# Banded attention, batch norm and a product-key expert feed-forward layer

A Trainium2 kernel in Tile, and a series of changes to it. Each change is traced through the code, then its result is given.

The first part runs layer norm, banded multi-head attention and projection for 16 images, with q and k split into three bf16 pieces. It then layer-normalises the sums, writes them transposed to DRAM as `xT` and gathers batch-norm statistics. The second part loops over 64 blocks of 128 tokens: it scales with `scale`, scores product keys, takes the top eight per head, softmaxes them, and turns the choices into one-hot rows and weighted columns, whose products weight the experts that `down`, `gelu` and `up` evaluate. In that part the wrappers `pe`, `dve`, `act` and `pool` keep each engine's instructions in code order, and Tile adds the semaphore waits between engines. Most SBUF tags there have two slots, and the PSUM pools `ps_w`, `ps_u`, `ps_x` and `ps_t` together take eight banks.

## The inputs

The reference program's inputs, by name, type and shape:

~~~text
L0_attn_x: float32 [16, 512, 128]
L0_attn_w_qkv: float32 [384, 128]
L0_attn_w_proj: float32 [128, 128]
L0_ffn_gamma: float32 [128]
L0_ffn_beta: float32 [128]
L0_ffn_w_q: float32 [2048, 128]
L0_ffn_keys: float32 [8, 32, 2, 128]
L0_ffn_key_in: float32 [1024, 128]
L0_ffn_key_out: float32 [1024, 128]
~~~

## The kernel

This version passes the check below.

~~~python
import math
from contextlib import ExitStack
from itertools import chain
import concourse.bass as bass
import concourse.tile as tile
from concourse import mybir
from concourse._compat import with_exitstack
from concourse.masks import make_identity
F32 = mybir.dt.float32
BF16 = mybir.dt.bfloat16
I32 = mybir.dt.int32
U32 = mybir.dt.uint32
U8 = mybir.dt.uint8
AF = mybir.ActivationFunctionType
ALU = mybir.AluOpType
AX = mybir.AxisListType
PSUM = bass.MemoryType.PSUM
P = 128
EPS = 1e-5
MASKED = 1e9
HIGHEST = 3.4028234663852886e38
LOWEST = -HIGHEST
def bc(ap, axis, n):
    ap = ap.unsqueeze(axis)
    shape = list(ap.shape)
    shape[axis] = n
    return ap.to_broadcast(shape)
def together(*steps):
    steps = list(steps)
    while steps:
        steps = [s for s in steps if next(s, steps) is not steps]
@with_exitstack
def kernel_body(
    ctx: ExitStack,
    tc: tile.TileContext,
    x: bass.AP,
    w_qkv: bass.AP,
    w_proj: bass.AP,
    gamma: bass.AP,
    beta: bass.AP,
    w_q: bass.AP,
    keys: bass.AP,
    key_in: bass.AP,
    key_out: bass.AP,
    out: bass.AP,
):
    nc = tc.nc
    B, T, D = x.shape
    NH = 16
    DK = D // NH
    NQ = T // P
    NG = NH // 4
    H, NK = keys.shape[0], keys.shape[1]
    NE = NK * NK
    NBLK = NE // P
    TOPK = 8
    CH = 4
    NCH = B // CH
    const = ctx.enter_context(tc.tile_pool(name="const", bufs=1))
    keep = ctx.enter_context(tc.tile_pool(name="keep", bufs=1))
    w_qkv_sb = const.tile([P, 3, D], F32, name="w_qkv_sb")
    nc.scalar.dma_start(w_qkv_sb, w_qkv.rearrange("(c o) d -> o c d", o=P))
    w_proj_sb = const.tile([P, D], F32, name="w_proj_sb")
    nc.scalar.dma_start(w_proj_sb, w_proj)
    xs = []
    for b in range(B):
        t = keep.tile([P, NQ, D], F32, name=f"x_{b}")
        nc.sync.dma_start(t, x[b].rearrange("(t p) d -> p t d", p=P))
        xs.append(t)
    ahead = ctx.enter_context(tc.tile_pool(name="ahead", bufs=2))
    gb = const.tile([P, 2], F32, name="gb")
    nc.scalar.dma_start(gb[:, 0:1], gamma.unsqueeze(1))
    nc.scalar.dma_start(gb[:, 1:2], beta.unsqueeze(1))
    NP, NC = P // 2, NE // (P // 2)
    key_out_sb = const.tile([P, NC, D], F32, name="key_out_sb")
    ident = const.tile([P, P], F32, name="ident")
    make_identity(nc, ident)
    ident_bf = const.tile([P, P], BF16, name="ident_bf")
    nc.vector.tensor_copy(ident_bf, ident)
    eps = const.tile([P, 1], F32, name="eps")
    nc.gpsimd.memset(eps, EPS)
    one = const.tile([P, 1], F32, name="one")
    nc.gpsimd.memset(one, 1.0)
    band_f = const.tile([P, 3, P], F32, name="band_f")
    nc.gpsimd.memset(band_f, 0.0)
    for i, sign in ((0, 1), (2, -1)):
        nc.gpsimd.affine_select(
            out=band_f[:, i], in_=band_f[:, i], compare_op=ALU.is_ge, fill=-MASKED,
            base=0, pattern=[[sign, P]], channel_multiplier=-sign,
        )
    band = const.tile([P, 3, P], BF16, name="band")
    nc.vector.tensor_copy(band, band_f)
    def counted(shape, pattern, dtype, name, base=0):
        t_i = const.tile([P] + shape, I32, name=f"{name}_i")
        nc.gpsimd.iota(t_i, pattern=pattern, base=base, channel_multiplier=0)
        if dtype == I32:
            return t_i
        t = const.tile([P] + shape, dtype, name=name)
        nc.vector.tensor_copy(t, t_i)
        return t
    nums_p = counted([NP], [[NC, NP]], F32, "nums_p")
    nums_c = counted([NC], [[1, NC]], F32, "nums_c")
    less_nums = const.tile([P, NP], BF16, name="less_nums")
    nc.vector.tensor_scalar_mul(less_nums, nums_p, -1.0)
    wqT = const.tile([P, D], F32, name="wqT")
    wkT = const.tile([P, D], F32, name="wkT")
    wvT = const.tile([P, D], F32, name="wvT")
    wprojT = const.tile([P, D], F32, name="wprojT")
    key_inT = const.tile([P, NC, NP], F32, name="key_inT")
    wsim = const.tile([P, H * 2 * NK], F32, name="wsim")
    xts = {}
    def load(b):
        xts[b] = ahead.tile([P, T], F32, tag="xt", name=f"xt_{b}")
        nc.sync.dma_start(xts[b], xT[b])
    far = ctx.enter_context(tc.tile_pool(name="far", bufs=1, space=bass.MemoryType.DRAM))
    xT = [far.tile([P, T], F32, name=f"xT_{b}") for b in range(B)]
    bn_st = keep.tile([P, B, 6], F32, name="bn_st")
    out_v = out.rearrange("b (t p) d -> b p t d", p=P)
    with ExitStack() as at:
        ln = at.enter_context(tc.tile_pool(name="ln", bufs=2))
        fix = at.enter_context(tc.tile_pool(name="fix", bufs=1))
        w2 = at.enter_context(tc.tile_pool(name="w2", bufs=2))
        w3 = at.enter_context(tc.tile_pool(name="w3", bufs=3))
        dr = at.enter_context(tc.tile_pool(name="dr", bufs=2, space=bass.MemoryType.DRAM))
        ps_s = at.enter_context(tc.tile_pool(name="ps_s", bufs=3, space=PSUM))
        ps_e = at.enter_context(tc.tile_pool(name="ps_e", bufs=3, space=PSUM))
        ps_o = at.enter_context(tc.tile_pool(name="ps_o", bufs=1, space=PSUM))
        ps_m = at.enter_context(tc.tile_pool(name="ps_m", bufs=1, space=PSUM))
        pw = at.enter_context(tc.tile_pool(name="pw", bufs=2))
        def mm(*args, **kw):
            tc.keep_in_program_order(nc.tensor.matmul(*args, **kw))
        def tr(out, in_, eye):
            tc.keep_in_program_order(nc.tensor.transpose(out, in_, eye))
        wt_ps = ps_e.tile([P, T], F32, tag="e", name="wt_ps")
        for c in range(3):
            tr(wt_ps[:, c * P : (c + 1) * P], w_qkv_sb[:, c], ident)
        tr(wt_ps[:, 3 * P :], w_proj_sb, ident)
        for c, w in enumerate((wqT, wkT, wvT, wprojT)):
            nc.vector.tensor_copy(w, wt_ps[:, c * P : (c + 1) * P])
        def weights_of_experts():
            for v in range(2):
                nc.sync.dma_start(
                    key_out_sb[v * NP : v * NP + NP], key_out.rearrange("(p c) d -> p c d", c=NC)
                )
            loads = [
                (f"key_in_{i}", key_in[4 * P * i : 4 * P * i + 4 * P].rearrange("(c p) d -> p c d", p=P))
                for i in range(2)
            ]
            loads.append(("keys", keys.rearrange("(c a) k p d -> (a k) c (p d)", c=2)))
            loads += [
                (f"w_q_{i}", w_q[4 * P * i : 4 * P * i + 4 * P].rearrange("(c k) d -> k c d", k=P))
                for i in range(4)
            ]
            raw = {}
            def fetch(i):
                if i < len(loads):
                    name, src = loads[i]
                    raw[i] = pw.tile([P, 4, D], F32, tag="raw", name=name)
                    dst = raw[i]
                    if name == "keys":
                        dst = dst.rearrange("q (c p) d -> q c (p d)", p=2)
                    nc.sync.dma_start(dst, src)
            fetch(0)
            fetch(1)
            yield
            yield
            yield
            keysT = fix.tile([P, 2, 2, P], F32, name="keysT")
            for i in range(len(loads)):
                w = raw.pop(i)
                ps = ps_m.tile([P, 4, P], F32, tag="m", name=f"prep_ps_{i}")
                if i < 3:
                    for c in range(4):
                        tr(ps[:, c], w[:, c], ident)
                else:
                    for c in range(4):
                        s, h = divmod(4 * (i - 3) + c, H)
                        mm(
                            ps[:, c, 0:NK], lhsT=w[:, c],
                            rhs=keysT[:, h // 4, s, (h % 4) * NK : (h % 4 + 1) * NK],
                            start=True, stop=True,
                        )
                if i < 2:
                    nc.scalar.copy(
                        key_inT[:, :, NP // 2 * i : NP // 2 * i + NP // 2],
                        ps.rearrange("d k (p c) -> d c (k p)", c=NC),
                    )
                elif i == 2:
                    nc.scalar.copy(keysT.rearrange("p c s k -> p (c s) k"), ps)
                else:
                    s, h = divmod(4 * (i - 3), H)
                    nc.scalar.copy(
                        wsim.rearrange("p (h s k) -> p h s k", s=2, k=NK)[:, h : h + 4, s],
                        ps[:, :, 0:NK],
                    )
                fetch(i + 2)
                yield
                yield
        VW = 32
        vaug = [fix.tile([P, NQ, NH, VW], F32, name=f"vaug_{i}") for i in range(3)]
        NR = 96
        zeros = fix.tile([P, T], BF16, name="zeros")
        nc.gpsimd.memset(zeros, 0.0)
        masked = fix.tile([P, 3 * P], BF16, name="masked")
        NU, NBUF = B * NG, 6
        qst = [fix.tile([P, 4, T], BF16, name=f"qst_{i}") for i in range(NBUF)]
        kst = [fix.tile([P, 4, T], BF16, name=f"kst_{i}") for i in range(NBUF)]
        def clear(i):
            nc.gpsimd.memset(qst[i].bitcast(F32), 0.0)
            nc.gpsimd.memset(kst[i].bitcast(I32), 0x3F803F80)
        clear(0)
        clear(1)
        pieced, attns, norms = {}, {}, {}
        tops, probs, outs = {}, {}, {}
        def ln_stats(bs, name, into):
            n = len(bs) * NQ
            mv = ln.tile([P, CH * NQ, 2], F32, tag=f"mv{name}", name=f"mv{name}_{bs[0]}", bufs=3)
            for i in range(n):
                st = ln.tile([P, 6], F32, tag="st", name=f"st{name}_{bs[0]}_{i}", bufs=4)
                nc.vector.bn_stats(st, xs[bs[i // NQ]][:, i % NQ])
                nc.vector.bn_aggr(mv[:, i], st)
                if i % NQ == NQ - 1:
                    yield
            rstd = ln.tile([P, CH * NQ], F32, tag=f"rs{name}", name=f"rs{name}_{bs[0]}", bufs=3)
            nc.scalar.activation(rstd[:, 0:n], mv[:, 0:n, 1], AF.Sqrt, bias=eps)
            nc.vector.reciprocal(rstd[:, 0:n], rstd[:, 0:n])
            for i, b in enumerate(bs):
                into[b] = mv[:, i * NQ : i * NQ + NQ], rstd[:, i * NQ : i * NQ + NQ]
            yield
        def normalised_T(b, mv, rstd, dst, tag):
            xn = w2.tile([P, NQ, D], F32, tag="xn", name=f"{tag}_{b}")
            for t in range(NQ):
                nc.gpsimd.tensor_scalar(
                    xn[:, t], xs[b][:, t], mv[:, t, 0:1], rstd[:, t : t + 1],
                    ALU.subtract, ALU.mult,
                )
                if t % 2:
                    yield
            ps = ps_m.tile([P, NQ, P], F32, tag="m", name=f"{tag}_ps_{b}")
            for t in range(NQ):
                tr(ps[:, t], xn[:, t], ident)
            nc.scalar.copy(dst, ps.rearrange("p t q -> p (t q)"))
            yield
        def pieces(full, dst, n):
            rest = w2.tile([P, T], F32, tag="rest", name=f"rest_{n}")
            nc.gpsimd.tensor_copy(dst[:, 0], full)
            yield
            nc.gpsimd.tensor_tensor(rest, full, dst[:, 0], ALU.subtract)
            yield
            nc.gpsimd.tensor_copy(dst[:, 1], rest)
            yield
            nc.gpsimd.tensor_tensor(dst[:, 2], rest, dst[:, 1], ALU.subtract)
            yield
        def prepare(b):
            xnT = w2.tile([P, T], F32, tag="xnT", name=f"xnT_{b}")
            yield from normalised_T(b, *norms.pop(b), xnT, "xn")
            for what, w in (("q", wqT), ("k", wkT)):
                ps = ps_m.tile([P, T], F32, tag="m", name=f"{what}_ps_{b}")
                mm(ps, lhsT=w, rhs=xnT, start=True, stop=True)
                full = w2.tile([P, T], F32, tag="full", name=f"{what}f_{b}")
                nc.scalar.mul(full, ps, 1.0 / math.sqrt(DK) if what == "q" else 1.0)
                yield
                pc = w2.tile([P, 3, T], BF16, tag="pc", name=f"{what}p_{b}")
                yield from pieces(full, pc, f"{what}_{b}")
                via = dr.tile([3, P, T], BF16, tag=f"{what}v", name=f"{what}v_{b}")
                nc.sync.dma_start(via.rearrange("s c t -> c s t"), pc)
                pieced[what, b] = via
            va = vaug[b % 3]
            if b < 3:
                nc.gpsimd.memset(va, 0.0)
                nc.gpsimd.memset(va[:, :, :, DK : DK + 1], 1.0)
            v_ps = ps_m.tile([P, NQ, NH, DK], F32, tag="m", name=f"v_ps_{b}")
            for t in range(NQ):
                mm(
                    v_ps[:, t].rearrange("p h k -> p (h k)"),
                    lhsT=xnT[:, t * P : (t + 1) * P], rhs=wvT, start=True, stop=True,
                )
            nc.scalar.copy(va[:, :, :, 0:DK], v_ps)
            yield
        def lay(n):
            b, g = divmod(n, NG)
            if 2 <= n < NBUF:
                clear(n)
            for what, st in (("q", qst[n % NBUF]), ("k", kst[n % NBUF])):
                src = pieced[what, b].rearrange("s (h d) t -> s d h t", d=DK)
                for i in range(3):
                    for j in range(3):
                        r = (3 * i + j) * DK
                        nc.sync.dma_start(
                            st[r : r + DK], src[i if what == "q" else j, :, 4 * g : 4 * g + 4]
                        )
            nc.sync.dma_start(qst[n % NBUF][NR : NR + 3], bc(zeros[0:3], 1, 4))
        def near(t):
            return [u for u in (t - 1, t, t + 1) if 0 <= u < NQ]
        def greatest(n, t):
            q, k = qst[n % NBUF], kst[n % NBUF]
            if t == 0:
                tops[n] = w2.tile([P, NQ, 4], F32, tag="mx", name=f"mx_{n}")
            us = near(t)
            k0, w = us[0] * P, len(us) * P
            from_u = P if t == 0 else 0
            for h in range(4):
                s_ps = ps_s.tile([P, 3, P], F32, tag="s", name=f"s_ps_{n}_{t}_{h}")
                s = s_ps.rearrange("p u k -> p (u k)")[:, 0:w]
                mm(
                    s, lhsT=q[:, h, t * P : (t + 1) * P], rhs=k[:, h, k0 : k0 + w],
                    start=True, stop=True,
                )
                nc.vector.tensor_tensor_reduce(
                    masked[:, 0:w], s, band.rearrange("p u k -> p (u k)")[:, from_u : from_u + w],
                    1.0, LOWEST, ALU.add, ALU.max, tops[n][:, t, h : h + 1],
                )
                yield
        def greatest_pieces(n):
            top = tops.pop(n)
            mp = w2.tile([P, NQ, 3, 4], BF16, tag="mp", name=f"mp_{n}")
            rest = w2.tile([P, NQ, 4], F32, tag="mr", name=f"mr_{n}")
            nc.gpsimd.tensor_scalar_mul(rest, top, -1.0)
            nc.gpsimd.tensor_copy(mp[:, :, 0], rest)
            nc.gpsimd.tensor_tensor(rest, rest, mp[:, :, 0], ALU.subtract)
            nc.gpsimd.tensor_copy(mp[:, :, 1], rest)
            nc.gpsimd.tensor_tensor(mp[:, :, 2], rest, mp[:, :, 1], ALU.subtract)
            tops[n] = mp
        def greatest_rows(n):
            mp = tops.pop(n)
            mT_ps = ps_m.tile([12, NQ, P], BF16, tag="m", name=f"mT_ps_{n}")
            for t in range(NQ):
                tr(mT_ps[:, t], mp[:, t].rearrange("p s h -> p (s h)"), ident_bf)
            mT = w2.tile([12, T], BF16, tag="mT", name=f"mT_{n}")
            nc.scalar.copy(mT, mT_ps.rearrange("r t q -> r (t q)"))
            for i in range(3):
                nc.sync.dma_start(qst[n % NBUF][NR + i : NR + i + 1], mT[4 * i : 4 * i + 4])
        def exponentials(n, u):
            q, k = qst[n % NBUF], kst[n % NBUF]
            ts = near(u)
            q0, w = ts[0] * P, len(ts) * P
            pT = w3.tile([P, 4, 3 * P], F32, tag="pT", name=f"pT_{n}_{u}")
            for h in range(4):
                e_ps = ps_e.tile([P, T], F32, tag="e", name=f"e_ps_{n}_{u}_{h}")
                mm(
                    e_ps[:, 0:w], lhsT=k[:, h, u * P : (u + 1) * P], rhs=q[:, h, q0 : q0 + w],
                    start=True, stop=True,
                )
                nc.scalar.activation(pT[:, h, 0:w], e_ps[:, 0:w], AF.Exp)
                if h % 2:
                    yield
            for t in ts:
                if t != u:
                    side = pT[:, :, (t - ts[0]) * P : (t - ts[0] + 1) * P]
                    sign = 1 if t < u else -1
                    nc.gpsimd.affine_select(
                        out=side, in_=side, compare_op=ALU.is_ge, fill=0.0, base=0,
                        pattern=[[0, 4], [sign, P]], channel_multiplier=-sign,
                    )
            probs[n, u] = pT
        def weigh(n, u):
            b, g = divmod(n, NG)
            ts = near(u)
            q0, w = ts[0] * P, len(ts) * P
            pT = probs.pop((n, u))
            if u == 0:
                outs[n] = ps_o.tile([P, T], F32, tag="o", name=f"o_ps_{n}")
            for j in range(4):
                mm(
                    outs[n][32 * j : 32 * j + 32, q0 : q0 + w], lhsT=vaug[b % 3][:, u, 4 * g + j],
                    rhs=pT[:, j, 0:w], start=u == 0, stop=u == NQ - 1, skip_group_check=True,
                )
            if u == NQ - 1:
                oT = w2.tile([P, T], F32, tag="oT", name=f"oT_{n}")
                nc.scalar.copy(oT, outs[n])
                outs[n] = oT
        def divide(n):
            b, g = divmod(n, NG)
            oT = outs.pop(n)
            if g == 0:
                attns[b] = w2.tile([P, NQ, NH, DK], F32, tag="attn", name=f"attn_{b}")
            t_ps = ps_m.tile([P, NQ, 4, VW], F32, tag="m", name=f"t_ps_{n}")
            for t in range(NQ):
                tr(t_ps[:, t].rearrange("p j k -> p (j k)"), oT[:, t * P : (t + 1) * P], ident)
            rec = w2.tile([P, NQ, 4], F32, tag="rec", name=f"rec_{n}")
            nc.vector.reciprocal(rec, t_ps[:, :, :, DK])
            nc.vector.tensor_tensor(
                attns[b][:, :, 4 * g : 4 * g + 4], t_ps[:, :, :, 0:DK], bc(rec, 3, DK), ALU.mult
            )
        def project(b):
            attn = attns.pop(b)
            a_ps = ps_m.tile([P, NQ, P], F32, tag="m", name=f"a_ps_{b}")
            for t in range(NQ):
                tr(a_ps[:, t], attn[:, t].rearrange("p h k -> p (h k)"), ident)
            aT = w2.tile([P, T], F32, tag="aT", name=f"aT_{b}")
            nc.scalar.copy(aT, a_ps.rearrange("p t q -> p (t q)"))
            yield
            y_ps = ps_m.tile([P, NQ, D], F32, tag="m", name=f"y_ps_{b}")
            for t in range(NQ):
                mm(y_ps[:, t], lhsT=aT[:, t * P : (t + 1) * P], rhs=wprojT, start=True, stop=True)
            nc.vector.tensor_add(xs[b], y_ps, xs[b])
        def second_norm(bs):
            into = {}
            yield from ln_stats(bs, "b", into)
            for b in bs:
                t = w2.tile([P, T], F32, tag="xiT", name=f"xiT_{b}")
                yield from normalised_T(b, *into[b], t, "xi")
                nc.vector.bn_stats(bn_st[:, b], t)
                nc.sync.dma_start(xT[b], t)
        AHEAD, LAID, LATE = 2, 4, 2
        for _ in ln_stats([0], "a", norms):
            pass
        preparing, beside, ending = iter(()), iter(()), iter(())
        for s in range(-2 * NG * NQ, (NU + 1) * NQ):
            n, u = divmod(s, NQ)
            b, g = divmod(n, NG)
            if g == u == 0 and b + 2 < B:
                preparing = prepare(b + 2)
            if g == u == 0 and b == -2:
                beside = chain(ln_stats([1], "a", norms), ln_stats([2, 3], "a", norms))
            if g == 2 and u == 0 and b == 0:
                beside = chain(beside, weights_of_experts())
            if u == 0 and g == 1 and b >= 0 and b % CH == 1 and b // CH + 1 < NCH:
                c = b // CH + 1
                beside = chain(beside, ln_stats(range(c * CH, c * CH + CH), "a", norms))
            if u == 0 and g == 2 and b % CH == 0 and b >= CH:
                beside = chain(beside, second_norm(range(b - CH, b)))
            if u == 0 and g == 1 and b == B - 1:
                beside = chain(beside, second_norm(range(B - CH, B - 1)))
                load(0)
                load(1)
            tops_of = greatest(n + AHEAD, u) if 0 <= n + AHEAD < NU else iter(())
            probs_of = exponentials(n, u) if 0 <= n < NU else iter(())
            next(tops_of, None)
            next(probs_of, None)
            next(tops_of, None)
            if 0 <= s - LATE < NU * NQ:
                weigh(*divmod(s - LATE, NQ))
            together(tops_of, probs_of)
            if u == 0 and 0 <= n + AHEAD - 1 < NU:
                greatest_pieces(n + AHEAD - 1)
            if u == 1 and 0 <= n + AHEAD - 1 < NU:
                greatest_rows(n + AHEAD - 1)
            if u == 2 and 0 <= n - 1 < NU:
                divide(n - 1)
                if n % NG == 0:
                    ending = project(n // NG - 1)
            elif u != 1:
                next(ending, None)
            next(preparing, None)
            if g == NG - 1 and u == NQ - 1:
                for _ in preparing:
                    pass
            next(beside, None)
            if u == NQ - 1 and 0 <= n + LAID < NU:
                lay(n + LAID)
        for _ in ending:
            pass
        for _ in chain(beside, second_norm([B - 1])):
            pass
    bn_mv = const.tile([P, 2], F32, name="bn_mv")
    nc.vector.bn_aggr(bn_mv, bn_st.rearrange("p b s -> p (b s)"))
    bn_a = const.tile([P, 1], F32, name="bn_a")
    nc.scalar.activation(bn_a, bn_mv[:, 1:2], AF.Sqrt, bias=eps)
    nc.vector.reciprocal(bn_a, bn_a)
    nc.vector.tensor_mul(bn_a, bn_a, gb[:, 0:1])
    b2 = ctx.enter_context(tc.tile_pool(name="b2", bufs=2))
    fix = ctx.enter_context(tc.tile_pool(name="fix_cols", bufs=1))
    ps_w = ctx.enter_context(tc.tile_pool(name="ps_w", bufs=2, space=PSUM))
    ps_u = ctx.enter_context(tc.tile_pool(name="ps_u", bufs=1, space=PSUM))
    ps_x = ctx.enter_context(tc.tile_pool(name="ps_x", bufs=3, space=PSUM))
    ps_t = ctx.enter_context(tc.tile_pool(name="ps_t", bufs=1, space=PSUM))
    HK = H * TOPK
    HT, QT = P // 2, P // 4
    NM = QT // 2
    HM = NM // 2
    halves = [slice(v * HT, v * HT + HT) for v in range(2)]
    class InOrder:
        def __init__(self, engine):
            self.engine = engine
        def __getattr__(self, name):
            op = getattr(self.engine, name)
            return lambda *args, **kw: tc.keep_in_program_order(op(*args, **kw))
    pe, dve, act, pool = (InOrder(e) for e in (nc.tensor, nc.vector, nc.scalar, nc.gpsimd))
    cols = []
    for m in range(2):
        col = fix.tile([P, 2, NM, 2, NC], F32, name=f"cols_{m}")
        pool.memset(col, 0.0)
        cols.append(col)
    xbs, downs, gels, gs, ups, outs_T = {}, {}, {}, {}, {}, {}
    sims, tops, cands, idxs, bytes_of, steps_of = {}, {}, {}, {}, {}, {}
    bests, ws, shares, places, shifts, words, nums, turned = {}, {}, {}, {}, {}, {}, {}, {}
    mines, rows, weights = {}, {}, {}
    def scale(b):
        xb = b2.tile([P, T], F32, tag="xb", name=f"xb_{b}")
        dve.tensor_scalar(xb, xts[b], bn_mv[:, 0:1], bn_a, ALU.subtract, ALU.mult)
        act.activation(xb, xb, AF.Identity, bias=gb[:, 1:2])
        xbs[b] = xb
    def down(b, k):
        if k == 0:
            gels[b] = b2.tile([P, NC, NQ, 2, QT], F32, tag="gel", name=f"gel_{b}")
        xt_v = xts[b].rearrange("d (t s v n) -> d v t s n", s=2, v=2, n=QT)
        d_ps = ps_x.tile([P, 2, NQ, 2, QT], F32, tag="x", name=f"dn_ps_{b}_{k}")
        for i in range(2):
            for v in range(2):
                pe.matmul(
                    d_ps[halves[v], i], lhsT=key_inT[:, 2 * k + i], rhs=xt_v[:, v],
                    start=i == 0, stop=i == 1, skip_group_check=True,
                )
        downs[b, k] = d_ps
    def gelu(b, k):
        act.activation(gels[b][:, 2 * k : 2 * k + 2], downs.pop((b, k)), AF.Gelu)
    def score(j):
        b, t = divmod(j, NQ)
        sims[j] = ps_x.tile([P, 2 * H, NK], F32, tag="x", name=f"sim_ps_{j}")
        pe.matmul(
            sims[j].rearrange("p c k -> p (c k)"), lhsT=xbs[b][:, t * P : (t + 1) * P], rhs=wsim,
            start=True, stop=True,
        )
    def take_scores(j):
        sim = b2.tile([P, 2 * H, NK], F32, tag="sim", name=f"sim_{j}")
        act.copy(sim, sims[j])
        sims[j] = sim
    def best_keys(j):
        top = b2.tile([P, H, 2, TOPK], F32, tag="top", name=f"top_{j}")
        tops[j] = top
        for c in range(2 * H):
            dve.max(top[:, c // 2, c % 2], sims[j][:, c])
            if c == 3:
                yield
    def sums_of_keys(j):
        cand = b2.tile([P, H, TOPK, TOPK], F32, tag="cand", name=f"cand_{j}")
        top = tops[j]
        pool.tensor_tensor(cand, bc(top[:, :, 0], 3, TOPK), bc(top[:, :, 1], 2, TOPK), ALU.add)
        cands[j] = cand
    def where_keys(j):
        idx = b2.tile([P, H, 2, TOPK], U32, tag="idx", name=f"idx_{j}")
        sim, top = sims.pop(j), tops.pop(j)
        for c in range(2 * H):
            dve.max_index(idx[:, c // 2, c % 2], top[:, c // 2, c % 2], sim[:, c])
        idxs[j] = idx
    def pack_keys(j):
        packed = b2.tile([P, H, 2, TOPK], U8, tag="packed", name=f"packed_{j}")
        act.copy(packed, idxs.pop(j))
        words_of = packed.rearrange("p h s k -> p (h s k)").bitcast(I32)
        words_of = words_of.rearrange("p (h s u) -> p s h u", h=H, s=2)
        step = b2.tile([P, 2, H], I32, tag="step", name=f"step_{j}")
        pool.tensor_tensor(step, words_of[:, :, :, 1], words_of[:, :, :, 0], ALU.subtract)
        bytes_of[j], steps_of[j] = words_of, step
    def best_sums(j):
        best = b2.tile([P, H, TOPK], F32, tag="best", name=f"best_{j}")
        for h in range(H):
            dve.max(best[:, h], cands[j][:, h].rearrange("p a b -> p (a b)"))
        bests[j] = best
    def less_greatest(j):
        w = b2.tile([P, H, TOPK], F32, tag="w", name=f"w_{j}")
        pool.tensor_tensor(w, bests[j], bc(bests[j][:, :, 0], 2, TOPK), ALU.subtract)
        act.activation(w, w, AF.Exp)
        ws[j] = w
    def where_sums(j):
        place = b2.tile([P, H, TOPK], U32, tag="place", name=f"place_{j}")
        best, cand = bests.pop(j), cands.pop(j)
        for h in range(H):
            dve.max_index(place[:, h], best[:, h], cand[:, h].rearrange("p a b -> p (a b)"))
        place = place.rearrange("p h k -> p (h k)")
        upper = b2.tile([P, 2, HK], U32, tag="upper", name=f"upper_{j}")
        shift = b2.tile([P, 2, HK], U32, tag="shift", name=f"shift_{j}")
        for i, right in enumerate((5, 2)):
            dve.tensor_scalar(
                upper[:, i], place, right, 1, ALU.logical_shift_right, ALU.bitwise_and
            )
        places[j], shifts[j] = upper, shift
        for i, left in enumerate((0, 3)):
            dve.tensor_scalar(
                shift[:, i], place, left, 24, ALU.logical_shift_left, ALU.bitwise_and
            )
    def pick_words(j):
        upper = places.pop(j).bitcast(I32).rearrange("p s (h k) -> p s h k", h=H)
        word = b2.tile([P, 2, H, TOPK], I32, tag="word", name=f"word_{j}")
        pool.tensor_tensor(word, upper, bc(steps_of.pop(j), 3, TOPK), ALU.mult)
        pool.tensor_tensor(word, word, bc(bytes_of.pop(j)[:, :, :, 0], 3, TOPK), ALU.add)
        words[j] = word
    def share_of(j):
        w = ws.pop(j)
        zs = b2.tile([P, H], F32, tag="zs", name=f"zs_{j}")
        dve.tensor_reduce(zs, w, AX.X, ALU.add)
        dve.reciprocal(zs, zs)
        share = b2.tile([P, H, TOPK], F32, tag="share", name=f"share_{j}")
        pool.tensor_tensor(share, w, bc(zs, 2, TOPK), ALU.mult)
        shares[j] = share
    def numbers(j):
        key = words.pop(j).rearrange("p s h k -> p s (h k)").bitcast(U32)
        dve.tensor_tensor(key, key, shifts.pop(j), ALU.logical_shift_right)
        num = b2.tile([P, 3, HK], U32, tag="num", name=f"num_{j}")
        dve.tensor_scalar(num[:, 0], key[:, 0], NK - 1, 5, ALU.bitwise_and, ALU.logical_shift_left)
        dve.tensor_scalar(num[:, 1], key[:, 1], NC, None, ALU.bitwise_and)
        dve.tensor_scalar(num[:, 2], key[:, 1], NC - 1, None, ALU.bitwise_and)
        nums[j] = num
    def turn(j):
        num = b2.tile([P, 3, HK], BF16, tag="num_bf", name=f"num_bf_{j}")
        act.copy(num, nums.pop(j))
        x_ps = ps_t.tile([P, 3, HT], F32, tag="t", name=f"x_ps_{j}")
        share = shares.pop(j).rearrange("p h k -> p (h k)")
        for i, (to, what, eye) in enumerate((
            (2, share, ident), (0, num[:, 0], ident_bf), (0, num[:, 1], ident_bf),
            (1, num[:, 2], ident_bf),
        )):
            for v in range(2):
                pe.matmul(
                    x_ps[halves[v], to], lhsT=what, rhs=eye[:, halves[v]],
                    start=i == 0, stop=i != 1, skip_group_check=True,
                )
        p_bf = b2.tile([P, HT], BF16, tag="p_bf", name=f"p_bf_{j}")
        act.copy(p_bf, x_ps[:, 0])
        wT = b2.tile([P, HT], F32, tag="wT", name=f"wT_{j}")
        act.copy(wT, x_ps[:, 2])
        turned[j] = x_ps, p_bf, wT
    def some(t, m, rows_of=slice(0, P)):
        return t.rearrange("p (v m n) -> p m v n", v=2, m=2)[rows_of, m]
    def ones_of_c(j):
        mine = b2.tile([P, 2, 2, NM, NC], BF16, tag="mine", name=f"mine_{j}")
        dve.tensor_tensor(
            mine.rearrange("p v m n c -> p (v m n) c"), bc(turned[j][0][:, 1], 2, NC),
            bc(nums_c, 1, HT), ALU.is_equal,
        )
        mines[j] = mine
    def weights_at_c(j, m):
        for s in range(2):
            pool.tensor_tensor(
                cols[m][halves[s], :, :, s], mines[j][halves[s], :, m],
                bc(some(turned[j][2], m, halves[s]), 3, NC), ALU.mult,
            )
    def ones_of_p(j, m):
        dve.tensor_tensor(
            rows[j, m][:, 0], bc(some(turned[j][0][:, 0], m)[:, 0], 2, NP), bc(nums_p, 1, NM),
            ALU.is_equal,
        )
    def other_ones_of_p(j, m):
        rows[j, m] = b2.tile([P, 2, NM, NP], F32, tag="row", name=f"row_{j}_{m}")
        for n in range(0, NM, HM):
            off_ps = ps_x.tile([P, HM, NP], F32, tag="x", name=f"off_ps_{j}_{m}_{n}")
            for start, rhs in (
                (True, bc(some(turned[j][1], m)[:, 1, n : n + HM], 2, NP)),
                (False, bc(less_nums, 1, HM)),
            ):
                pe.matmul(off_ps, lhsT=ident_bf, rhs=rhs, start=start, stop=not start)
            off_p = b2.tile([P, HM, NP], BF16, tag="off_p", name=f"off_p_{j}_{m}_{n}")
            act.activation(off_p, off_ps, AF.Square)
            act.activation(rows[j, m][:, 1, n : n + HM], off_p, AF.Relu, bias=one, scale=-1.0)
    def weigh(j, m):
        row, col = rows.pop((j, m)), cols[m]
        w_ps = ps_w.tile([P, NM, 2 * NC], F32, tag="w", name=f"w_ps_{j}_{m}")
        for n in range(NM):
            for v in range(2):
                pe.matmul(
                    w_ps[halves[v], n], lhsT=row[:, v, n],
                    rhs=col[:, v, n].rearrange("p s c -> p (s c)"),
                    start=n == 0, stop=True, skip_group_check=True,
                )
        weights[j, m] = w_ps
    def take_weights(j, m):
        b, t = divmod(j, NQ)
        if t == m == 0:
            gs[b] = b2.tile([P, NC, NQ, 2, QT], F32, tag="g", name=f"g_{b}")
        g = gs[b][:, :, t, :, m * NM : m * NM + NM]
        act.copy(g, weights.pop((j, m)).rearrange("p n (s c) -> p c s n", s=2))
    def weigh_experts(j, m):
        b, t = divmod(j, NQ)
        g = gs[b][:, :, t, :, m * NM : m * NM + NM]
        pool.tensor_tensor(g, g, gels[b][:, :, t, :, m * NM : m * NM + NM], ALU.mult)
    def up(b, cs):
        if 0 in cs:
            ups[b] = ps_u.tile([P, 2, 512], F32, tag="u", name=f"up_ps_{b}")
        for c in cs:
            for v in range(2):
                pe.matmul(
                    ups[b][:, v, 0 : T // 2], lhsT=key_out_sb[halves[v], c],
                    rhs=gs[b][halves[v], c].rearrange("p t s n -> p (t s n)"),
                    start=c == 0, stop=c == NC - 1,
                )
        if NC - 1 in cs:
            oT = b2.tile([P, 2 * NQ, 2, QT], F32, tag="oT", name=f"oT_{b}")
            act.copy(oT, ups.pop(b)[:, :, 0 : T // 2].rearrange("d v (t n) -> d t v n", n=QT))
            outs_T[b] = oT
    def finish(b):
        oT = outs_T.pop(b)
        o_ps = ps_x.tile([P, NQ, D], F32, tag="x", name=f"o_ps_{b}")
        for t in range(NQ):
            pe.transpose(
                o_ps[:, t], oT[:, 2 * t : 2 * t + 2].rearrange("d s v n -> d (s v n)"), ident
            )
        outs_T[b] = o_ps
    def store(b):
        o_sb = b2.tile([P, NQ, D], F32, tag="o_sb", name=f"o_sb_{b}")
        dve.tensor_add(o_sb, outs_T.pop(b), xs[b])
        nc.sync.dma_start(out_v[b], o_sb)
    NB = B * NQ
    scale(0)
    score(0)
    take_scores(0)
    for _ in best_keys(0):
        pass
    sums_of_keys(0)
    for k in range(3):
        down(0, k)
        gelu(0, k)
    def fill(i, place):
        b, t = divmod(i, NQ)
        k = 2 * (t - 1)
        if t % 2:
            if b + 1 == B:
                return
            if place == 0:
                for n in range(3):
                    down(b + 1, k + n)
                gelu(b + 1, k)
                gelu(b + 1, k + 1)
            else:
                down(b + 1, k + 3)
                gelu(b + 1, k + 2)
                gelu(b + 1, k + 3)
        elif t == 0:
            if b > 1:
                up(b - 2, range(8, 14) if place == 0 else range(14, NC))
        elif b > 0:
            up(b - 1, range(6) if place == 0 else range(6, 8))
    for i in range(NB + 1):
        b, t = divmod(i, NQ)
        now, before, behind = i < NB, i > 0, i + 1 < NB
        if now:
            where_keys(i)
            if t == 0 and 0 < b < B - 1:
                load(b + 1)
        if behind:
            score(i + 1)
        if before:
            take_weights(i - 1, 0)
            weigh(i - 1, 1)
        if now:
            pack_keys(i)
        if behind:
            take_scores(i + 1)
        if now:
            best_sums(i)
            less_greatest(i)
        if before:
            weigh_experts(i - 1, 0)
            take_weights(i - 1, 1)
        if i == 0:
            for k in range(3, 8):
                down(0, k)
                gelu(0, k)
        if t == 1 and b > 1:
            finish(b - 2)
        fill(i, 0)
        if now:
            where_sums(i)
            pick_words(i)
            share_of(i)
        if t == 1 and b > 1:
            store(b - 2)
        if before:
            weigh_experts(i - 1, 1)
        if not now:
            break
        tops_of = best_keys(i + 1) if behind else iter(())
        next(tops_of, None)
        numbers(i)
        for _ in tops_of:
            pass
        turn(i)
        other_ones_of_p(i, 0)
        ones_of_c(i)
        if behind:
            sums_of_keys(i + 1)
        weights_at_c(i, 0)
        ones_of_p(i, 0)
        other_ones_of_p(i, 1)
        ones_of_p(i, 1)
        weights_at_c(i, 1)
        fill(i, 1)
        weigh(i, 0)
        if t == 2 and b + 1 < B:
            scale(b + 1)
    up(B - 2, range(14, NC))
    finish(B - 2)
    store(B - 2)
    up(B - 1, range(NC))
    finish(B - 1)
    store(B - 1)
_INS = [
    "L0_attn_x", "L0_attn_w_qkv", "L0_attn_w_proj", "L0_ffn_gamma", "L0_ffn_beta",
    "L0_ffn_w_q", "L0_ffn_keys", "L0_ffn_key_in", "L0_ffn_key_out",
]
_OUTS = [((16, 512, 128), "float32")]
def kernel(**inputs):
    import numpy as _np
    import concourse.bacc as _bacc
    import concourse.tile as _tile
    from concourse import mybir as _mybir
    from concourse.bass_utils import run_bass_kernel_spmd as _run
    nc = _bacc.Bacc("TRN2", target_bir_lowering=False, num_devices=1)
    arrays, args = {}, []
    for name in _INS:
        a = _np.ascontiguousarray(inputs[name])
        arrays[f"in_{name}_dram"] = a
        args.append(
            nc.dram_tensor(
                f"in_{name}_dram", a.shape, _mybir.dt.from_np(a.dtype), kind="ExternalInput"
            ).ap()
        )
    for i, (shape, dtype) in enumerate(_OUTS):
        dt = _mybir.dt.from_np(_np.dtype(dtype))
        args.append(nc.dram_tensor(f"out_{i}_dram", shape, dt, kind="ExternalOutput").ap())
    with _tile.TileContext(nc) as tc:
        kernel_body(tc, *args)
    r = _run(nc, [arrays], core_ids=[0])
    got = tuple(r.results[0][f"out_{i}_dram"] for i in range(len(_OUTS)))
    return got[0]
~~~

## The check

Each version is built for the chip and then run in the instruction-level simulator with its race detector on. The run must end, and the outputs must be finite and agree with the reference within bounds. A version can fail by a data race (a PSUM bank conflict among them), a semaphore race, a deadlock, NaN or inf, wrong values, a read of memory that it has not written, or a refusal by the build. The simulator fills memory that was never written with NaN and refuses most reads of bytes that still belong to an earlier tile. Tile gives a tile its slot at its first write; tiles of one tag take their slots in the order in which the code first writes them, while other ready work may be reordered; a deadlock over slots is found when the kernel is built.

## Change 1, to the kernel above

~~~diff
--- before.py
+++ after.py
@@ -459,6 +459,9 @@
     nc.scalar.activation(bn_a, bn_mv[:, 1:2], AF.Sqrt, bias=eps)
     nc.vector.reciprocal(bn_a, bn_a)
     nc.vector.tensor_mul(bn_a, bn_a, gb[:, 0:1])
+    bn_b = const.tile([P, 1], F32, name="bn_b")
+    nc.vector.tensor_mul(bn_b, bn_mv[:, 0:1], bn_a)
+    nc.vector.tensor_sub(bn_b, gb[:, 1:2], bn_b)
     b2 = ctx.enter_context(tc.tile_pool(name="b2", bufs=2))
     fix = ctx.enter_context(tc.tile_pool(name="fix_cols", bufs=1))
     ps_w = ctx.enter_context(tc.tile_pool(name="ps_w", bufs=2, space=PSUM))
@@ -488,8 +491,7 @@
     mines, rows, weights = {}, {}, {}
     def scale(b):
         xb = b2.tile([P, T], F32, tag="xb", name=f"xb_{b}")
-        dve.tensor_scalar(xb, xts[b], bn_mv[:, 0:1], bn_a, ALU.subtract, ALU.mult)
-        act.activation(xb, xb, AF.Identity, bias=gb[:, 1:2])
+        act.activation(xb, xts[b], AF.Identity, bias=bn_b, scale=bn_a)
         xbs[b] = xb
     def down(b, k):
         if k == 0:
~~~

The change precomputes `bn_b` as `gb[:, 1:2]` minus the mean times `bn_a`, and `scale` becomes one scalar-engine `activation` with `bn_a` as scale and `bn_b` as bias. Two things are to be checked: whether `bn_a * x + bn_b` equals the former normalisation for every channel, and whether the new rounding of `xb` leaves the selections made from `score` within the bounds.

`bn_mv[:, 0:1]` holds the mean m, and `bn_a` holds `gb[:, 0:1]` over the standard deviation, one value per channel and partition. The version it starts from forms (x - m) * `bn_a` and adds `gb[:, 1:2]`. The new lines make `bn_b` equal to `gb[:, 1:2]` - m * `bn_a`, after the last write of `bn_a`, so `bn_a` * x + `bn_b` expands to the same expression in every channel. `activation` computes func(scale * in + bias), and `AF.Identity` returns it.

`xts[b]` holds layer-normalised rows of 128 values, so each magnitude stays below 12, and so does m. The old path rounds a subtraction, a product and a sum; the new one rounds one fused multiply-add per element, plus a product and a difference per channel in `bn_b`. All are fp32 roundings of about 6e-8. `score` then sums 128 fp32 products, with roundings of that size in either form. `dve.max` can choose differently only between scores that agree to this level, and the starting kernel's choices already rest on fp32 agreement of the same order. The selections stay exposed at the same order.

Verdict: it passes the check.

Result: the version passed the check.

## Change 2, on top of change 1

~~~diff
--- before.py
+++ after.py
@@ -491,7 +491,8 @@
     mines, rows, weights = {}, {}, {}
     def scale(b):
         xb = b2.tile([P, T], F32, tag="xb", name=f"xb_{b}")
-        act.activation(xb, xts[b], AF.Identity, bias=bn_b, scale=bn_a)
+        dve.tensor_scalar(xb, xts[b], bn_mv[:, 0:1], bn_a, ALU.subtract, ALU.mult)
+        act.activation(xb, xb, AF.Identity, bias=gb[:, 1:2])
         xbs[b] = xb
     def down(b, k):
         if k == 0:
~~~

The change returns `scale` to two steps, a vector-engine subtract and multiply followed by an in-place scalar-engine bias add, and leaves the computation of `bn_b` in place. Two things are to be checked: whether a `bn_b` tile that is written and read only while it is computed is accepted, and whether the added `dve` instruction can always get its `xb` slot in the fixed engine order.

`bn_b` has a slot of its own in `const`. `nc.vector.tensor_mul(bn_b, ...)` writes all of it, and `tensor_sub` reads it and writes it in place. Both source columns, `bn_mv[:, 0:1]` and `gb[:, 1:2]`, are written before. No unwritten byte is read, and a result that nobody reads breaks no rule: `masked` in `greatest` is also only written. `scale` now uses `bn_mv`, `bn_a` and `gb`, which gives (x - m) * `bn_a` + beta.

Tag `xb` has two slots. `scale(0)` stands before the loop and `scale(1)` at i = 2, so both find free slots. Later, `scale(b + 1)` at i = 4b + 2 needs the slot of image b - 1. That tile's last reader is `score(4b - 1)`, called at i = 4b - 2, four iterations earlier. `pe`, `dve`, `act` and `pool` keep code order, so the new `dve` instruction waits only on instructions that stand earlier in the code, and no circle can form. The in-place `act` step follows its write, and the first `score` of image b + 1 comes at i = 4b + 3.

Verdict: it passes the check.

Result: the version passed the check.

## Change 3, on top of change 1

~~~diff
--- before.py
+++ after.py
@@ -488,7 +488,7 @@
     xbs, downs, gels, gs, ups, outs_T = {}, {}, {}, {}, {}, {}
     sims, tops, cands, idxs, bytes_of, steps_of = {}, {}, {}, {}, {}, {}
     bests, ws, shares, places, shifts, words, nums, turned = {}, {}, {}, {}, {}, {}, {}, {}
-    mines, rows, weights = {}, {}, {}
+    mines, rows, weights, wTs = {}, {}, {}, {}
     def scale(b):
         xb = b2.tile([P, T], F32, tag="xb", name=f"xb_{b}")
         act.activation(xb, xts[b], AF.Identity, bias=bn_b, scale=bn_a)
@@ -561,7 +561,8 @@
             dve.max_index(place[:, h], best[:, h], cand[:, h].rearrange("p a b -> p (a b)"))
         place = place.rearrange("p h k -> p (h k)")
         upper = b2.tile([P, 2, HK], U32, tag="upper", name=f"upper_{j}")
-        shift = b2.tile([P, 2, HK], U32, tag="shift", name=f"shift_{j}")
+        turned[j] = ps_t.tile([P, 8, HT], F32, tag="t", name=f"x_ps_{j}")
+        shift = turned[j][:, 3:5].bitcast(U32)
         for i, right in enumerate((5, 2)):
             dve.tensor_scalar(
                 upper[:, i], place, right, 1, ALU.logical_shift_right, ALU.bitwise_and
@@ -585,9 +586,19 @@
         share = b2.tile([P, H, TOPK], F32, tag="share", name=f"share_{j}")
         pool.tensor_tensor(share, w, bc(zs, 2, TOPK), ALU.mult)
         shares[j] = share
+    def turn_shares(j):
+        share = shares.pop(j).rearrange("p h k -> p (h k)")
+        for v in range(2):
+            pe.matmul(
+                turned[j][halves[v], 2], lhsT=share, rhs=ident[:, halves[v]],
+                start=True, stop=True, skip_group_check=True,
+            )
+        wTs[j] = b2.tile([P, HT], F32, tag="wT", name=f"wT_{j}")
+        act.copy(wTs[j], turned[j][:, 2])
     def numbers(j):
-        key = words.pop(j).rearrange("p s h k -> p s (h k)").bitcast(U32)
-        dve.tensor_tensor(key, key, shifts.pop(j), ALU.logical_shift_right)
+        key = shifts.pop(j)
+        word = words.pop(j).rearrange("p s h k -> p s (h k)").bitcast(U32)
+        dve.tensor_tensor(key, word, key, ALU.logical_shift_right)
         num = b2.tile([P, 3, HK], U32, tag="num", name=f"num_{j}")
         dve.tensor_scalar(num[:, 0], key[:, 0], NK - 1, 5, ALU.bitwise_and, ALU.logical_shift_left)
         dve.tensor_scalar(num[:, 1], key[:, 1], NC, None, ALU.bitwise_and)
@@ -596,22 +607,16 @@
     def turn(j):
         num = b2.tile([P, 3, HK], BF16, tag="num_bf", name=f"num_bf_{j}")
         act.copy(num, nums.pop(j))
-        x_ps = ps_t.tile([P, 3, HT], F32, tag="t", name=f"x_ps_{j}")
-        share = shares.pop(j).rearrange("p h k -> p (h k)")
-        for i, (to, what, eye) in enumerate((
-            (2, share, ident), (0, num[:, 0], ident_bf), (0, num[:, 1], ident_bf),
-            (1, num[:, 2], ident_bf),
-        )):
+        x_ps = turned[j]
+        for i, (to, what) in enumerate(((0, num[:, 0]), (0, num[:, 1]), (1, num[:, 2]))):
             for v in range(2):
                 pe.matmul(
-                    x_ps[halves[v], to], lhsT=what, rhs=eye[:, halves[v]],
-                    start=i == 0, stop=i != 1, skip_group_check=True,
+                    x_ps[halves[v], to], lhsT=what, rhs=ident_bf[:, halves[v]],
+                    start=False, stop=i != 0, skip_group_check=True,
                 )
         p_bf = b2.tile([P, HT], BF16, tag="p_bf", name=f"p_bf_{j}")
         act.copy(p_bf, x_ps[:, 0])
-        wT = b2.tile([P, HT], F32, tag="wT", name=f"wT_{j}")
-        act.copy(wT, x_ps[:, 2])
-        turned[j] = x_ps, p_bf, wT
+        turned[j] = x_ps, p_bf, wTs.pop(j)
     def some(t, m, rows_of=slice(0, P)):
         return t.rearrange("p (v m n) -> p m v n", v=2, m=2)[rows_of, m]
     def ones_of_c(j):
@@ -762,6 +767,7 @@
             break
         tops_of = best_keys(i + 1) if behind else iter(())
         next(tops_of, None)
+        turn_shares(i)
         numbers(i)
         for _ in tops_of:
             pass
~~~

The change allocates `x_ps` in `where_sums`, keeps the shifts and keys in its columns, and transposes the shares earlier in `turn_shares`. Two things are to be checked: whether the `start=True` matmuls of `turn_shares` leave columns 0 and 1 ready for `turn`'s `start=False` matmuls, and whether every read of the previous `x_ps` precedes the shift writes in the engines' order.

`turned[j]` is `[P, 8, HT]` in F32, 8 x 64 x 4 = 2048 bytes, one bank. `turn_shares` writes block 2 with two `start=True` matmuls, on partitions 0-63 and 64-127. The Trainium skill's page on PSUM states that such a matmul clears the written-bits of the whole bank over the quadrants it writes, and leaves other data alone. Blocks 0 and 1 are therefore clear in all four quadrants, and the shifts in blocks 3 and 4 keep their values. `pe` keeps code order, so in `turn` `num[:, 0]` overwrites block 0, `num[:, 1]` adds to it, and `num[:, 2]` overwrites block 1.

Tag `t` has one slot, which block i takes at its first shift write in `where_sums(i)`. The previous tile is read by the `act` copies of `turn_shares` and `turn` and by `numbers`, `ones_of_c` and two `ones_of_p` on `dve`, all in iteration i - 1. `other_ones_of_p` and `weights_at_c` read `p_bf` and `wT` in SBUF. Every wait points back in the code. In `numbers` only `key` is a PSUM input; `word` lies in SBUF.

Verdict: it passes the check.

Result: the version passed the check.

## Change 4, on top of change 1

~~~diff
--- before.py
+++ after.py
@@ -468,6 +468,7 @@
     ps_u = ctx.enter_context(tc.tile_pool(name="ps_u", bufs=1, space=PSUM))
     ps_x = ctx.enter_context(tc.tile_pool(name="ps_x", bufs=3, space=PSUM))
     ps_t = ctx.enter_context(tc.tile_pool(name="ps_t", bufs=1, space=PSUM))
+    ps_h = ctx.enter_context(tc.tile_pool(name="ps_h", bufs=1, space=PSUM))
     HK = H * TOPK
     HT, QT = P // 2, P // 4
     NM = QT // 2
@@ -488,7 +489,7 @@
     xbs, downs, gels, gs, ups, outs_T = {}, {}, {}, {}, {}, {}
     sims, tops, cands, idxs, bytes_of, steps_of = {}, {}, {}, {}, {}, {}
     bests, ws, shares, places, shifts, words, nums, turned = {}, {}, {}, {}, {}, {}, {}, {}
-    mines, rows, weights = {}, {}, {}
+    mines, rows, weights, here = {}, {}, {}, {}
     def scale(b):
         xb = b2.tile([P, T], F32, tag="xb", name=f"xb_{b}")
         act.activation(xb, xts[b], AF.Identity, bias=bn_b, scale=bn_a)
@@ -523,7 +524,7 @@
         tops[j] = top
         for c in range(2 * H):
             dve.max(top[:, c // 2, c % 2], sims[j][:, c])
-            if c == 3:
+            if c == 7:
                 yield
     def sums_of_keys(j):
         cand = b2.tile([P, H, TOPK, TOPK], F32, tag="cand", name=f"cand_{j}")
@@ -561,7 +562,8 @@
             dve.max_index(place[:, h], best[:, h], cand[:, h].rearrange("p a b -> p (a b)"))
         place = place.rearrange("p h k -> p (h k)")
         upper = b2.tile([P, 2, HK], U32, tag="upper", name=f"upper_{j}")
-        shift = b2.tile([P, 2, HK], U32, tag="shift", name=f"shift_{j}")
+        here[j] = ps_h.tile([P, 3, HT], F32, tag="h", name=f"h_ps_{j}")
+        shift = here[j][:, 1:3].bitcast(U32)
         for i, right in enumerate((5, 2)):
             dve.tensor_scalar(
                 upper[:, i], place, right, 1, ALU.logical_shift_right, ALU.bitwise_and
@@ -579,15 +581,17 @@
         words[j] = word
     def share_of(j):
         w = ws.pop(j)
-        zs = b2.tile([P, H], F32, tag="zs", name=f"zs_{j}")
-        dve.tensor_reduce(zs, w, AX.X, ALU.add)
-        dve.reciprocal(zs, zs)
+        zs = b2.tile([P, H, TOPK // 2], F32, tag="zs", name=f"zs_{j}")
+        pool.tensor_tensor(zs, w[:, :, 0:4], w[:, :, 4:8], ALU.add)
+        pool.tensor_tensor(zs[:, :, 0:2], zs[:, :, 0:2], zs[:, :, 2:4], ALU.add)
+        pool.tensor_tensor(zs[:, :, 0], zs[:, :, 0], zs[:, :, 1], ALU.add)
         share = b2.tile([P, H, TOPK], F32, tag="share", name=f"share_{j}")
-        pool.tensor_tensor(share, w, bc(zs, 2, TOPK), ALU.mult)
+        pool.tensor_tensor(share, w, bc(zs[:, :, 0], 2, TOPK), ALU.mult)
         shares[j] = share
     def numbers(j):
-        key = words.pop(j).rearrange("p s h k -> p s (h k)").bitcast(U32)
-        dve.tensor_tensor(key, key, shifts.pop(j), ALU.logical_shift_right)
+        key = shifts.pop(j)
+        word = words.pop(j).rearrange("p s h k -> p s (h k)").bitcast(U32)
+        dve.tensor_tensor(key, word, key, ALU.logical_shift_right)
         num = b2.tile([P, 3, HK], U32, tag="num", name=f"num_{j}")
         dve.tensor_scalar(num[:, 0], key[:, 0], NK - 1, 5, ALU.bitwise_and, ALU.logical_shift_left)
         dve.tensor_scalar(num[:, 1], key[:, 1], NC, None, ALU.bitwise_and)
@@ -596,21 +600,21 @@
     def turn(j):
         num = b2.tile([P, 3, HK], BF16, tag="num_bf", name=f"num_bf_{j}")
         act.copy(num, nums.pop(j))
-        x_ps = ps_t.tile([P, 3, HT], F32, tag="t", name=f"x_ps_{j}")
-        share = shares.pop(j).rearrange("p h k -> p (h k)")
+        x_ps = ps_t.tile([P, 2, HT], F32, tag="t", name=f"x_ps_{j}")
+        share, h_ps = shares.pop(j).rearrange("p h k -> p (h k)"), here.pop(j)
         for i, (to, what, eye) in enumerate((
-            (2, share, ident), (0, num[:, 0], ident_bf), (0, num[:, 1], ident_bf),
-            (1, num[:, 2], ident_bf),
+            (x_ps[:, 0], num[:, 0], ident_bf), (x_ps[:, 0], num[:, 1], ident_bf),
+            (x_ps[:, 1], num[:, 2], ident_bf), (h_ps[:, 0], share, ident),
         )):
             for v in range(2):
                 pe.matmul(
-                    x_ps[halves[v], to], lhsT=what, rhs=eye[:, halves[v]],
-                    start=i == 0, stop=i != 1, skip_group_check=True,
+                    to[halves[v]], lhsT=what, rhs=eye[:, halves[v]],
+                    start=i in (0, 3), stop=i != 0, skip_group_check=True,
                 )
         p_bf = b2.tile([P, HT], BF16, tag="p_bf", name=f"p_bf_{j}")
         act.copy(p_bf, x_ps[:, 0])
         wT = b2.tile([P, HT], F32, tag="wT", name=f"wT_{j}")
-        act.copy(wT, x_ps[:, 2])
+        act.copy(wT, h_ps[:, 0])
         turned[j] = x_ps, p_bf, wT
     def some(t, m, rows_of=slice(0, P)):
         return t.rearrange("p (v m n) -> p m v n", v=2, m=2)[rows_of, m]
@@ -667,17 +671,17 @@
         pool.tensor_tensor(g, g, gels[b][:, :, t, :, m * NM : m * NM + NM], ALU.mult)
     def up(b, cs):
         if 0 in cs:
-            ups[b] = ps_u.tile([P, 2, 512], F32, tag="u", name=f"up_ps_{b}")
+            ups[b] = ps_u.tile([P, 2, T // 2], F32, tag="u", name=f"up_ps_{b}")
         for c in cs:
             for v in range(2):
                 pe.matmul(
-                    ups[b][:, v, 0 : T // 2], lhsT=key_out_sb[halves[v], c],
+                    ups[b][:, v], lhsT=key_out_sb[halves[v], c],
                     rhs=gs[b][halves[v], c].rearrange("p t s n -> p (t s n)"),
-                    start=c == 0, stop=c == NC - 1,
+                    start=c == v == 0, stop=c == NC - 1, skip_group_check=True,
                 )
         if NC - 1 in cs:
             oT = b2.tile([P, 2 * NQ, 2, QT], F32, tag="oT", name=f"oT_{b}")
-            act.copy(oT, ups.pop(b)[:, :, 0 : T // 2].rearrange("d v (t n) -> d t v n", n=QT))
+            act.copy(oT, ups.pop(b).rearrange("d v (t n) -> d t v n", n=QT))
             outs_T[b] = oT
     def finish(b):
         oT = outs_T.pop(b)
~~~

The change moves the shifts and transposed shares to a new PSUM pool `ps_h`, sums the weights on `pool`, shifts the yield in `best_keys`, and packs `up` into one bank. Two things are to be checked: whether `share_of` multiplies `w` by the reciprocal of its sum, and whether one `start` at `c == v == 0` serves both halves of `ups[b]` in that bank.

Three `pool.tensor_tensor` adds leave in `zs[:, :, 0]` the sum Z of a head's eight weights, and the next instruction multiplies `w` by it. No `reciprocal` is left in `share_of`. The greatest weight is exp(0) = 1, so Z lies between 1 and 8, and a head's shares add to Z squared. That is a fault, but one of values, visible only when finished outputs are compared.

`ups[b]` is now 2 x 256 x 4 = 2048 bytes, so both halves lie in one bank. The matmul at `c == v == 0` clears the bank's written-bits on all 128 partitions, so the first v = 1 matmul finds columns 256-511 clear and overwrites them. The bits are served. But `lhsT=key_out_sb[halves[v], c]` has 64 rows from partition 0 or from partition 64: two row tiles. The Trainium skill's page on PSUM says different row tiles may not write one bank and quadrant at once. `InOrder` fixes only the issue order, and no wait stands between the two. They meet unordered in `up(0, range(6))` at i = 6, before `store(0)` at i = 9.

Verdict: it fails with a data race.

Result: the version failed with a data race.

~~~text
PsumBankConflict: PSUM bank conflict (core 0): PE WRITE(up_ps_0_14183) and the earlier PE WRITE(up_ps_0_14183) both use PSUM bank 2, partitions 0-31, and nothing orders them: the earlier instruction is PE instruction #6925 and engine PE is only synchronized with PE instructions through #6855. PSUM collision: two Tensor Engine matmuls from different row tiles (stationary operands at SBUF partitions 0 and 64, tiling mode 64x128) write the same PSUM bank quadrant (partitions 0-127 and 0-127) without ordering. The PE array runs different row tiles of one tiling mode concurrently; on trn2 this is NRT error 1004 (PSUM_COLLISION) at 4 or more fp32 columns per matmul and silently wrong sums at 1-2 columns. Order the two with a semaphore wait, or put them on different banks. (neuron-cc's scheduler fences such pairs, in a pass concourse does not run; Tile serializes the accesses to each PSUM bank.)
[cut]
~~~

## Change 5, on top of change 3

~~~diff
--- before.py
+++ after.py
@@ -552,8 +552,9 @@
     def less_greatest(j):
         w = b2.tile([P, H, TOPK], F32, tag="w", name=f"w_{j}")
         pool.tensor_tensor(w, bests[j], bc(bests[j][:, :, 0], 2, TOPK), ALU.subtract)
-        act.activation(w, w, AF.Exp)
-        ws[j] = w
+        turned[j] = ps_t.tile([P, 8, HT], F32, tag="t", name=f"x_ps_{j}")
+        ws[j] = turned[j][:, 5].rearrange("p (h k) -> p h k", h=H)
+        act.activation(ws[j], w, AF.Exp)
     def where_sums(j):
         place = b2.tile([P, H, TOPK], U32, tag="place", name=f"place_{j}")
         best, cand = bests.pop(j), cands.pop(j)
@@ -582,9 +583,8 @@
         w = ws.pop(j)
         zs = b2.tile([P, H], F32, tag="zs", name=f"zs_{j}")
         dve.tensor_reduce(zs, w, AX.X, ALU.add)
-        dve.reciprocal(zs, zs)
         share = b2.tile([P, H, TOPK], F32, tag="share", name=f"share_{j}")
-        pool.tensor_tensor(share, w, bc(zs, 2, TOPK), ALU.mult)
+        dve.tensor_tensor(share, w, bc(zs, 2, TOPK), ALU.divide)
         shares[j] = share
     def turn_shares(j):
         share = shares.pop(j).rearrange("p h k -> p (h k)")
~~~

The change writes the exponentials into a `ps_t` tile taken in `less_greatest` and forms `share` with a vector-engine divide. Two things are to be checked: whether the single slot of tag `t` can serve the tiles taken in `less_greatest` and `where_sums` in the order of the `dve` instructions up to `share_of`, and whether the divide by `zs` gives the same normalised `share`.

Pool `ps_t` has `bufs=1`, and both `less_greatest` and `where_sums` now call `ps_t.tile` with tag `t` for the same j. At i = 0, `act.activation(ws[j], w, AF.Exp)` makes the first write of the first tile and takes the only slot. `turned[j]` is then rebound, but `ws[j]` still views the first tile, and its readers are the `tensor_reduce` and the divide of `share_of`. In between, `where_sums(0)` reaches the first write of the second tile, the `dve.tensor_scalar` into `shift[:, 0]`.

That instruction waits for the slot, 0 of 1 free. The slot is released after `tensor_reduce` and the divide have read `w`. Both are `dve` instructions that stand behind the `tensor_scalar`, and `dve` keeps code order, so neither can go first. The circle closes within block 0, and the build cannot schedule it.

As arithmetic, the divide takes `w` over `bc(zs, 2, TOPK)`, one PSUM input and one SBUF input, which equals `w` times the reciprocal of the sum up to rounding. The slot decides.

Verdict: it deadlocks.

Result: the version deadlocked.

~~~text
DeadlockException: Deadlock detected!
Tile x_ps_0_12888 (needed by I-12891, InstTensorScalarPtr from kernel.py::481) is waiting for a slot of tag 't' of pool 'ps_t' (bufs=1); all of that tag's slots are held by x_ps_0_12846.
Tile xt_3_14559 (needed by I-14560, InstDMACopy from kernel.py::114) is waiting for a slot of tag 'xt' of pool 'ahead' (bufs=2); all of that tag's slots are held by xt_1_12235, xt_2_13680.
If the tiles on a line above must be live at the same time, raise bufs= for their tag or give some of them another tag.
  line 818, in kernel: with _tile.TileContext(nc) as tc:
~~~

## Change 6, on top of change 3

~~~diff
--- before.py
+++ after.py
@@ -582,9 +582,8 @@
         w = ws.pop(j)
         zs = b2.tile([P, H], F32, tag="zs", name=f"zs_{j}")
         dve.tensor_reduce(zs, w, AX.X, ALU.add)
-        dve.reciprocal(zs, zs)
         share = b2.tile([P, H, TOPK], F32, tag="share", name=f"share_{j}")
-        pool.tensor_tensor(share, w, bc(zs, 2, TOPK), ALU.mult)
+        dve.tensor_tensor(share, w, bc(zs, 2, TOPK), ALU.mult)
         shares[j] = share
     def turn_shares(j):
         share = shares.pop(j).rearrange("p h k -> p (h k)")
~~~

The change drops the `reciprocal` of `zs` in `share_of` and moves the multiply that produces `share` from `pool` to `dve`. Two things are to be checked: whether the `zs` that multiplies `w` makes the shares of each head sum to one, and whether the multiply's new place in the `dve` order leaves `share` complete before `turn_shares` reads it.

`dve.tensor_reduce(zs, w, AX.X, ALU.add)` leaves in `zs` the sum Z of the eight weights of each head, and the next use of `zs` is the `ALU.mult` with `w`. `less_greatest` subtracts the head's greatest sum before `AF.Exp`, so the greatest weight is 1 and Z lies between 1 and 8. The shares of a head are therefore w * Z and add to Z squared, where a softmax needs w / Z and a total of 1. Each share is too large by a factor of Z squared, up to 64.

The multiply stands behind the `tensor_reduce` in the `dve` order and before `turn_shares(i)` in the code. Tile makes the multiply wait for `zs` and the matmuls wait for `share`, so the data is complete when read; the order holds.

Nothing later divides again. `turn_shares` carries the shares into `wT`, `weights_at_c` into `cols`, `weigh` and `take_weights` into `gs`, and `up` sums the experts with these weights. `store` adds `xs[b]` unscaled, so the expert part of the output is inflated and the values are wrong.

Verdict: it gives wrong values.

Result: the version gave wrong values.

~~~text
output 0 (16, 512, 128): relative error 1.437e+00 (under 2e-2 is asked for); farthest at (14, 218, 60): 22.685226440429688 for 1.805264949798584
~~~

## Change 7, on top of change 3

~~~diff
--- before.py
+++ after.py
@@ -672,13 +672,13 @@
         pool.tensor_tensor(g, g, gels[b][:, :, t, :, m * NM : m * NM + NM], ALU.mult)
     def up(b, cs):
         if 0 in cs:
-            ups[b] = ps_u.tile([P, 2, 512], F32, tag="u", name=f"up_ps_{b}")
+            ups[b] = ps_u.tile([P, 2, T // 2], F32, tag="u", name=f"up_ps_{b}")
         for c in cs:
             for v in range(2):
                 pe.matmul(
-                    ups[b][:, v, 0 : T // 2], lhsT=key_out_sb[halves[v], c],
+                    ups[b][:, v], lhsT=key_out_sb[halves[v], c],
                     rhs=gs[b][halves[v], c].rearrange("p t s n -> p (t s n)"),
-                    start=c == 0, stop=c == NC - 1,
+                    start=c == v == 0, stop=c == NC - 1, skip_group_check=True,
                 )
         if NC - 1 in cs:
             oT = b2.tile([P, 2 * NQ, 2, QT], F32, tag="oT", name=f"oT_{b}")
~~~

The change shrinks `ups[b]` to `T // 2` columns per half, so both halves share one PSUM bank, and sets `start` only at `c == v == 0`. Two things are to be checked: whether the first matmul of the second half overwrites its columns without a `start` of its own, and whether matmuls from the two `halves` of `key_out_sb` may write the same bank.

`ups[b]` is 2 x 256 x 4 = 2048 bytes, exactly one bank, with v = 0 in columns 0-255 and v = 1 in columns 256-511. The matmul at `c == v == 0` has 128 output rows, so its start clears the written-bits of the whole bank in all four quadrants and sets only those of columns 0-255. The first v = 1 matmul finds its bits clear and would overwrite; later ones would add. The accumulation needs no second start.

`lhsT=key_out_sb[halves[v], c]` takes 64 rows, from partition 0 for v = 0 and from partition 64 for v = 1, so the two matmuls use different row tiles of the array, which run concurrently. Both write partitions 0-127 of the same bank, 256 fp32 columns each. The Trainium skill's page on PSUM says that row tiles may not do this at once and that software must order them. `pe` only keeps issue order, and both matmuls read finished data in `gs[b]` and `key_out_sb`, so no wait separates them. In `up(0, range(6))` at i = 6 the second write races the first.

Verdict: it fails with a data race.

Result: the version failed with a data race.

~~~text
PsumBankConflict: PSUM bank conflict (core 0): PE WRITE(up_ps_0_14168) and the earlier PE WRITE(up_ps_0_14168) both use PSUM bank 2, partitions 0-31, and nothing orders them: the earlier instruction is PE instruction #6925 and engine PE is only synchronized with PE instructions through #6855. PSUM collision: two Tensor Engine matmuls from different row tiles (stationary operands at SBUF partitions 0 and 64, tiling mode 64x128) write the same PSUM bank quadrant (partitions 0-127 and 0-127) without ordering. The PE array runs different row tiles of one tiling mode concurrently; on trn2 this is NRT error 1004 (PSUM_COLLISION) at 4 or more fp32 columns per matmul and silently wrong sums at 1-2 columns. Order the two with a semaphore wait, or put them on different banks. (neuron-cc's scheduler fences such pairs, in a pass concourse does not run; Tile serializes the accesses to each PSUM bank.)
[cut]
~~~
